# A change to a kernel

A Trainium2 kernel in Tile for eight cores. Each change is traced through the code before it is run; then its result is given, and at the end why.

## The inputs

From the reference program:

~~~python
kernel_name = 'mk_adj_preln_d2_adj_1024_4aee23'
def setup_float32(seed: int = 0):
    np.random.seed(seed)
    _w = jnp.asarray
    def _rec_inputs():
        import jax
        import jax.numpy as jnp
        _gk = jax.random.key(0)
        x = -0.0003929 + 0.9999 * jax.random.normal(jax.random.fold_in(_gk, 1), (32, 512, 1024), jnp.float32)
        _a = jax.random.bernoulli(jax.random.fold_in(_gk, 2), 0.015625, (512, 512))
        _a = jnp.logical_or(_a, jnp.swapaxes(_a, -1, -2))
        _a = jnp.logical_or(_a, jnp.eye(512, dtype=bool))
        _af = _a.astype(jnp.float32)
        _af = _af * jax.random.uniform(jax.random.fold_in(_gk, 3), (512, 512), jnp.float32, 0.05, 0.198159)
        adj = _af
        return x, adj
    x, adj = _rec_inputs()
    def _L0_gnn_setup():
        import jax, jax.numpy as jnp
        import numpy as np
        NEG_SLOPE = 0.01
        key = jax.random.key(0)
        k1, k2, k3, k4, k5 = jax.random.split(key, 5)
        B, C, N, O = (32, 512, 1024, 512)
        x = jax.random.normal(k1, (B, C, N), dtype=jnp.float32)
        wq = jax.random.normal(k2, (C,), dtype=jnp.float32) * (1.0 / np.sqrt(C))
        wk = jax.random.normal(k3, (C,), dtype=jnp.float32) * (1.0 / np.sqrt(C))
        wm = jax.random.normal(k4, (O, C), dtype=jnp.float32) * (1.0 / np.sqrt(C))
        bm = jax.random.normal(k5, (O,), dtype=jnp.float32) * 0.01
        return {'x': x, 'wq': wq, 'wk': wk, 'wm': wm, 'bm': bm}
    _L0_gnn_all = _L0_gnn_setup()
    _L0_gnn_in = {k: v for k, v in _L0_gnn_all.items() if k in ('wq', 'wk', 'bm', )}
    del _L0_gnn_all
    def _L1_gnn_setup():
        import jax, jax.numpy as jnp
        import numpy as np
        DIM = 199
        K_HOP = 3
        def _khop_support(n, k):
            A = np.eye(n, dtype=np.float64)
            idx = np.arange(n)
            A[idx, (idx + 1) % n] = 1.0
            A[(idx + 1) % n, idx] = 1.0
            S = np.linalg.matrix_power(A, k)
            return (S > 0).astype(np.float32)
        key = jax.random.key(0)
        kx, kk = jax.random.split(key)
        batch, n, f = (256, DIM, 1024)
        x = jax.random.normal(kx, (batch, n, f), dtype=jnp.float32)
        support = jnp.asarray(_khop_support(n, K_HOP))
        limit = float(np.sqrt(6.0 / (n + n)))
        kernel = jax.random.uniform(kk, (n, n), minval=-limit, maxval=limit, dtype=jnp.float32)
        bias = jnp.zeros((f,), dtype=jnp.float32)
        return {'x': x, 'support': support, 'kernel': kernel, 'bias': bias}
    _L1_gnn_all = _L1_gnn_setup()
    _L1_gnn_in = {k: v for k, v in _L1_gnn_all.items() if k in ('bias', )}
    del _L1_gnn_all
    return {
        "x": x,
        "adj": adj,
        "L0_gnn_wq": _L0_gnn_in["wq"],
        "L0_gnn_wk": _L0_gnn_in["wk"],
        "L0_gnn_bm": _L0_gnn_in["bm"],
        "L1_gnn_bias": _L1_gnn_in["bias"],
    }
def setup_inputs():
    return {k: jnp.asarray(v).astype(jnp.bfloat16) for k, v in setup_float32(0).items()}
~~~

## The kernel

This version passes the check below.

~~~python
import numpy as np
import concourse.bass as bass
from concourse import mybir
from concourse.libnrt import get_dma_mask_from_physical, logical_to_physical_core_id, PhysicalAddress
from concourse.masks import make_identity
BF = mybir.dt.bfloat16
F32 = mybir.dt.float32
ACT = mybir.ActivationFunctionType
ALU = mybir.AluOpType
AX = mybir.AxisListType
NB = 4
C = 512
N = 1024
P = 128
KC = C // P
NJ = N // P
HB = 512
EPS = 1e-5
def input_shard_spec():
    return {"x": (("core_a", "core_b", "hbm"), None, None)}
def _rank0(arm):
    base = arm.logical - arm.logical % 8
    phys = logical_to_physical_core_id(base, arm.node_id_4, trn_type="TRN2")
    pa = PhysicalAddress.from_phys(phys, node_id=arm.node_id_4)
    return pa, get_dma_mask_from_physical(arm.pa.phys, phys)
def _incs(arm):
    res = {}
    for r in range(1, 8):
        ph = logical_to_physical_core_id(arm.logical + r, arm.node_id_4, trn_type="TRN2")
        res[r] = bin(get_dma_mask_from_physical(ph, arm.pa.phys)).count("1")
    return res
def kernel(tc, ins, outs):
    nc = tc.nc
    x, adj = ins["x"], ins["adj"]
    wq_d, wk_d, bm_d, bias_d = ins["L0_gnn_wq"], ins["L0_gnn_wk"], ins["L0_gnn_bm"], ins["L1_gnn_bias"]
    out = outs[0]
    out_v = out.rearrange("(r b) (m p) n -> b m p r n", r=8, b=NB, m=KC)
    NBD = NB - 1
    stage = [nc.dram_tensor(f"stg{s}", [P, 7, N], BF) for s in range(NBD * KC)]
    groups = [list(range(8))]
    POOL_SP = [mybir.EngineType.Pool, mybir.EngineType.SP]
    with (
        tc.tile_pool(name="const", bufs=1) as cp,
        tc.tile_pool(name="work", bufs=2) as wp,
        tc.tile_pool(name="psum", bufs=2, space=bass.MemoryType.PSUM) as pp,
        tc.manual_schedule(engines={mybir.EngineType.PE}),
    ):
        def big(name, shape=(P, N)):
            return pp.tile(list(shape), F32, name=name, tag="big", bufs=3)
        def small(name, shape, dt=F32):
            return pp.tile(list(shape), dt, name=name, tag="u", bufs=2)
        xts = [wp.tile([P, KC, N], BF, name=f"x{b}", tag="x", bufs=4) for b in range(NB)]
        adj_sb = cp.tile([P, KC, C], BF, name="adj_sb")
        wqk = cp.tile([P, 2, KC], BF, name="wqk")
        bm16 = cp.tile([P, KC], BF, name="bm16")
        bias_bc = cp.tile([P, N], BF, name="bias_bc")
        def load_x(b, c):
            nc.sync.dma_start(out=xts[b][:, c, :], in_=x[b, c * P:(c + 1) * P, :])
        for c in range(KC):
            load_x(0, c)
        nc.sync.dma_start(out=adj_sb[:], in_=adj.rearrange("(k p) m -> p k m", p=P))
        nc.scalar.dma_start(out=wqk[:, 0, :], in_=wq_d.rearrange("(k p) -> p k", p=P))
        nc.scalar.dma_start(out=wqk[:, 1, :], in_=wk_d.rearrange("(k p) -> p k", p=P))
        nc.scalar.dma_start(out=bm16[:], in_=bm_d.rearrange("(k p) -> p k", p=P))
        for b in range(1, NB):
            for c in range(KC):
                load_x(b, c)
        nc.sync.dma_start(out=bias_bc[:], in_=bias_d.rearrange("(o n) -> o n", o=1).broadcast_to([P, N]))
        ident = cp.tile([P, P], BF, name="ident")
        make_identity(nc, ident[:])
        identf = cp.tile([P, P], F32, name="identf")
        make_identity(nc, identf[:])
        ones1 = cp.tile([P, 1], BF, name="ones1")
        nc.vector.memset(ones1[:], 1.0)
        onesf = cp.tile([1, P], F32, name="onesf")
        nc.vector.memset(onesf[:], 1.0)
        nhalf = cp.tile([P, 1], F32, name="nhalf")
        nc.vector.memset(nhalf[:], -0.5)
        sel = cp.tile([2 * NJ, 2 * NJ, P], BF, name="sel")
        nc.gpsimd.memset(sel[:], 0.0)
        nc.gpsimd.affine_select(out=sel[:], in_=sel[:], compare_op=ALU.not_equal, fill=1.0, base=0,
                                pattern=[[-1, 2 * NJ], [0, P]], channel_multiplier=1)
        adjT = cp.tile([P, KC, C], BF, name="adjT")
        def adj_transpose(c):
            pt = small("pt", [P, C], BF)
            for o in range(KC):
                nc.tensor.transpose(pt[:, o * P:(o + 1) * P], adj_sb[:, o, c * P:(c + 1) * P], ident[:])
            if c < 2:
                nc.scalar.copy(adjT[:, c, :], pt[:])
            else:
                nc.vector.tensor_copy(adjT[:, c, :], pt[:])
        bm = cp.tile([P, KC], F32, name="bm")
        W = cp.tile([P, KC, C], BF, name="W")
        def ln_chunk(xc, hc, dve_out=False):
            st = wp.tile([P, 2, 6], F32, name="st", bufs=4)
            mv = wp.tile([P, 2], F32, name="mv", bufs=4)
            for s in range(2):
                nc.vector.bn_stats(st[:, s, :], xc[:, s * HB:(s + 1) * HB])
            nc.vector.bn_aggr(mv[:], st[:])
            ve = wp.tile([P, 1], F32, name="ve", bufs=4)
            nc.vector.tensor_scalar(ve[:], mv[:, 1:2], EPS, None, op0=ALU.add)
            ngm = wp.tile([P, 1], F32, name="ngm", bufs=4)
            nc.vector.tensor_scalar(ngm[:], mv[:, 0:1], -1.0, None, op0=ALU.mult)
            rstd = wp.tile([P, 1], F32, name="rstd", bufs=4)
            nc.gpsimd.tensor_tensor(rstd[:], ve[:], nhalf[:], op=ALU.pow)
            nmr = wp.tile([P, 1], F32, name="nmr", bufs=4)
            nc.gpsimd.tensor_tensor(nmr[:], ngm[:], rstd[:], op=ALU.mult)
            nc.scalar.activation(hc, xc, ACT.Relu, bias=nmr[:], scale=rstd[:])
        S = {}
        def stage_ln1(b):
            h = wp.tile([P, KC, N], BF, name="h")
            for c in range(KC):
                ln_chunk(xts[b][:, c, :], h[:, c, :])
            S["h", b] = h
        def psq_ops(b, order):
            h = S["h", b]
            psq = small("psq", [P, NJ, 2])
            S["psq", b] = psq
            def op(i, j, c):
                nc.tensor.matmul(psq[:, j, :], h[:, c, j * P:(j + 1) * P], wqk[:, :, c],
                                 start=i == 0, stop=i == NJ * KC - 1, skip_group_check=True)
            return [lambda i=i, j=j, c=c: op(i, j, c) for i, (j, c) in enumerate(order)]
        def bcast_half(colsT, j0, s, dst):
            pu = small("pu", [P, HB])
            for q in range(4):
                nc.tensor.matmul(pu[:, q * P:(q + 1) * P], sel[0:colsT.shape[0], j0 + s * 4 + q, :], colsT[:], start=True, stop=True)
            nc.scalar.copy(dst[:, s * HB:(s + 1) * HB], pu[:])
        def chain_ops(b):
            R = {}
            def c1():
                qk = wp.tile([P, NJ, 2], F32, name="qk")
                nc.vector.tensor_copy(qk[:], S["psq", b][:])
                m1 = wp.tile([P, 1], F32, name="m1")
                nc.vector.tensor_reduce(m1[:], qk[:, :, 0], axis=AX.X, op=ALU.max)
                pm = small("pm", [1, P])
                nc.tensor.transpose(pm[:], m1[:], identf[:])
                mx = wp.tile([1, 1], F32, name="mx")
                nc.vector.tensor_reduce(mx[:], pm[:], axis=AX.X, op=ALU.max)
                R["qk"], R["mx"] = qk, mx
            def c2():
                qk = R["qk"]
                pb = small("pb", [P, 1])
                nc.tensor.matmul(pb[:], onesf[:], R["mx"][:], start=True, stop=True)
                qm = wp.tile([P, 1], F32, name="qm")
                nc.vector.tensor_copy(qm[:], pb[:])
                t2m = wp.tile([P, 2 * NJ], F32, name="t2m")
                nc.vector.tensor_scalar(t2m[:, 0:NJ], qk[:, :, 1], qm[:], 0.0, op0=ALU.add, op1=ALU.min)
                nc.vector.tensor_scalar(t2m[:, NJ:2 * NJ], qk[:, :, 1], qm[:], 0.0, op0=ALU.add, op1=ALU.max)
                uv = wp.tile([P, 2 * NJ], F32, name="uv")
                nc.scalar.activation(uv[:, 0:NJ], t2m[:, 0:NJ], ACT.Exp, scale=0.99)
                nc.scalar.activation(uv[:, NJ:], t2m[:, NJ:], ACT.Exp, scale=-0.99)
                dq = wp.tile([P, NJ], F32, name="dq")
                nc.vector.tensor_scalar(dq[:], qk[:, :, 0], qm[:], None, op0=ALU.subtract)
                AC = wp.tile([P, 2, NJ], F32, name="AC")
                nc.scalar.activation(AC[:, 1, :], dq[:], ACT.Exp, scale=0.01)
                nc.scalar.activation(AC[:, 0, :], dq[:], ACT.Exp, scale=1.0)
                R["uv"], R["AC"] = uv, AC
            def c3():
                put = small("put", [2 * NJ, P])
                nc.tensor.transpose(put[:], R["uv"][:], identf[:])
                uvT = wp.tile([2 * NJ, P], BF, name="uvT")
                nc.vector.tensor_copy(uvT[:], put[:])
                R["uvT"] = uvT
                S["uv", b] = (wp.tile([P, N], BF, name="U"), wp.tile([P, N], BF, name="V"), R["AC"])
            def bc(i, s):
                bcast_half(R["uvT"], i * NJ, s, S["uv", b][i])
            return [c1, c2, c3] + [lambda i=i, s=s: bc(i, s) for i in (1, 0) for s in range(2)]
        def g_new(b):
            S["GT", b] = wp.tile([P, NJ, C], BF, name="GT")
        def g_mm(b, pg, jj, i, c):
            nc.tensor.matmul(pg[:, i * C:(i + 1) * C], S["h", b][:, c, (2 * jj + i) * P:(2 * jj + i + 1) * P], adjT[:, c, :], start=c == 0, stop=c == KC - 1)
        def g_out(b, pg, jj):
            nc.scalar.copy(S["GT", b][:, 2 * jj:2 * jj + 2, :], pg[:].rearrange("p (a b) -> p a b", a=2))
        def stage_g(b, side):
            g_new(b)
            k = 0
            for jj in range(NJ // 2):
                pg = big("pg")
                for i in range(2):
                    for c in range(KC):
                        g_mm(b, pg, jj, i, c)
                        for f in side.get(k, ()):
                            f()
                        k += 1
                g_out(b, pg, jj)
        def e_new(b):
            S["E", b] = wp.tile([P, NJ, N], BF, name="E")
        def e_chunk(b, j):
            U, V, AC = S["uv", b]
            E = S["E", b]
            t1 = wp.tile([P, N], BF, name="t1", bufs=3)
            nc.scalar.activation(t1[:], V[:], ACT.Copy, scale=AC[:, 1, j:j + 1])
            t2 = wp.tile([P, N], BF, name="t2", bufs=3)
            nc.vector.tensor_scalar(t2[:], U[:], AC[:, 0, j:j + 1], None, op0=ALU.mult)
            nc.vector.tensor_tensor(E[:, j, :], t1[:], t2[:], op=ALU.max)
        def stage_e(b):
            e_new(b)
            for j in range(NJ):
                e_chunk(b, j)
        def z_ops(b):
            E = S["E", b]
            psz = small("psz", [P, NJ])
            S["psz", b] = psz
            def op(j, m):
                nc.tensor.matmul(psz[:, m:m + 1], E[:, j, m * P:(m + 1) * P], ones1[:],
                                 start=j == 0 and m == 0, stop=j == NJ - 1 and m == NJ - 1, skip_group_check=True)
            return op
        def z_chain(b):
            R = {}
            def z1():
                zc = wp.tile([P, NJ], F32, name="zc")
                nc.vector.reciprocal(zc[:], S["psz", b][:])
                pzt = small("pzt", [NJ, P])
                nc.tensor.transpose(pzt[:], zc[:], identf[:])
                zT = wp.tile([NJ, P], BF, name="zT")
                nc.vector.tensor_copy(zT[:], pzt[:])
                R["zT"] = zT
            def z2():
                zinv = wp.tile([P, N], BF, name="zinv")
                for s in range(2):
                    bcast_half(R["zT"], 0, s, zinv)
                S["zinv", b] = zinv
            return z1, z2
        def agg_mm(b, pa, o, j, s):
            nc.tensor.matmul(pa[:, s * HB:(s + 1) * HB], S["GT", b][:, j, o * P:(o + 1) * P], S["E", b][:, j, s * HB:(s + 1) * HB], start=j == 0, stop=j == NJ - 1)
        def agg_out(b, pa, o):
            xt, h2 = xts[b], S["h2", b]
            t = wp.tile([P, N], BF, name="t")
            nc.vector.tensor_tensor(t[:], pa[:], S["zinv", b][:], op=ALU.mult)
            nc.scalar.activation(t[:], t[:], ACT.Relu, bias=bm[:, o:o + 1], scale=1.0)
            x1 = wp.tile([P, N], BF, name="x1", bufs=2)
            nc.vector.tensor_tensor(x1[:], xt[:, o, :], t[:], op=ALU.add)
            ln_chunk(x1[:], h2[:, o, :])
            nc.gpsimd.tensor_tensor(xt[:, o, :], x1[:], bias_bc[:], op=ALU.add)
        def run_agg(b, nfirst, side):
            S["h2", b] = wp.tile([P, KC, N], BF, name="h2")
            zop = z_ops(b)
            z1, z2 = z_chain(b)
            pas = [big("pa") for _ in range(nfirst)]
            k = 0
            for j in range(NJ):
                for o in range(nfirst):
                    for s in range(2):
                        agg_mm(b, pas[o], o, j, s)
                        if o == 0:
                            for m in range(4 * s, 4 * s + 4):
                                zop(j, m)
                        for f in side.get(k, ()):
                            f()
                        k += 1
            pend = list(enumerate(pas))
            for o in range(nfirst, KC):
                pa = big("pa")
                for j in range(NJ):
                    for s in range(2):
                        agg_mm(b, pa, o, j, s)
                        if o == nfirst and (j, s) == (1, 1):
                            z1()
                        if o == nfirst and (j, s) == (4, 1):
                            z2()
                            for oo, pp_ in pend:
                                agg_out(b, pp_, oo)
                            pend = []
                        for f in side.get(k, ()):
                            f()
                        k += 1
                agg_out(b, pa, o)
        def send(cc, todo, sync):
            for arm in tc.SwitchCoreId(POOL_SP, n=256):
                rank = arm.logical % 8
                if rank == 0:
                    cc.wait_entry_barrier(synchronizes=sync)
                    for y, rounds in todo:
                        b, m = y[1]
                        nc.sync.dma_start(out=out_v[b, m, :, 0, :], in_=y[0][:])
                        for sem, dst, rs in rounds:
                            lo, hi = rs[0], rs[-1] + 1
                            cc.wait_inc(sem, sum(_incs(arm)[r] for r in rs), acquire=[dst(lo, hi)])
                            src = dst(lo, hi)
                            if hi - lo == 1:
                                nc.sync.dma_start(out=out_v[b, m, :, lo, :], in_=src)
                            else:
                                nc.sync.dma_start(out=out_v[b, m, :, lo:hi, :], in_=src)
                else:
                    pa0, mask = _rank0(arm)
                    for y, rounds in todo:
                        for sem, dst, rs in rounds:
                            if rank in rs:
                                cc.remote_dma(dst(rank, rank + 1), y[0][:], remote_sem=sem, pid=pa0.pnc, routing_id=pa0.rid, dma_engine_mask=mask)
        def mid_dst(s):
            def f(lo, hi):
                return stage[s][:, lo - 1, :] if hi - lo == 1 else stage[s][:, lo - 1:hi - 1, :]
            return f
        def l1_mm(b, dst, m, c, s):
            nc.tensor.matmul(dst, W[:, c, m * P:(m + 1) * P], S["h2", b][:, c, s * HB:(s + 1) * HB], start=c == 0, stop=c == KC - 1)
        def stage_l1(b, cc, nsplit):
            todo = []
            for m in range(KC):
                py = big("py")
                for c in range(KC):
                    for s in range(2):
                        l1_mm(b, py[:, s * HB:(s + 1) * HB], m, c, s)
                y = wp.tile([P, N], BF, name="y", bufs=6)
                nc.vector.tensor_tensor(y[:], py[:], xts[b][:, m, :], op=ALU.add)
                s = b * KC + m
                todo.append(((y, (b, m)), [(cc.sems[s], mid_dst(s), range(1, 8))]))
                if len(todo) == KC // nsplit:
                    send(cc, todo, [stage[(b * KC + t[0][1][1])][:] for t in todo])
                    todo = []
        stage_ln1(0)
        for c in range(KC):
            adj_transpose(c)
        g_new(0)
        pq = psq_ops(0, [(j, c) for c in range(KC) for j in range(NJ)])
        pgs = [big("pg") for _ in range(3)]
        for c in range(KC):
            if c == KC - 1:
                for j in range(NJ):
                    pq.pop(0)()
            for jj in range(3):
                for i in range(2):
                    g_mm(0, pgs[jj], jj, i, c)
            if c < KC - 1:
                for j in range(NJ):
                    pq.pop(0)()
        ch = chain_ops(0)
        ch[0]()
        for jj in range(3):
            g_out(0, pgs[jj], jj)
        nc.vector.tensor_copy(bm[:], bm16[:])
        nc.vector.tensor_tensor(W[:], adj_sb[:], adj_sb[:], op=ALU.mult)
        pg = big("pg")
        for i in range(2):
            for c in range(KC):
                g_mm(0, pg, 3, i, c)
            ch[1 + i]()
        for f in ch[3:]:
            f()
        g_out(0, pg, 3)
        stage_e(0)
        with tc.collective(replica_groups=groups, shared_outs=[s[:] for s in stage], sems=NBD * KC) as cc:
            for b in range(NBD):
                stage_ln1(b + 1)
                side = {}
                pq = psq_ops(b + 1, [(j, c) for j in range(NJ) for c in range(KC)])
                for i in range(16):
                    side[24 + i] = [pq[2 * i], pq[2 * i + 1]]
                ch = chain_ops(b + 1)
                side[50] = [ch[0]]
                side[60] = [ch[1]]
                run_agg(b, 2 if b == 0 else 1, side)
                stage_g(b + 1, {6: [ch[2]], 14: [ch[3]], 18: [ch[4]], 22: [ch[5]], 26: [ch[6]]})
                stage_e(b + 1)
                stage_l1(b, cc, 2 if b == NBD - 1 else 1)
        b = NB - 1
        run_agg(b, 1, {})
        ltiles = [wp.tile([P, KC, N], BF, name=f"lx{i}", tag="x", bufs=4) for i in range(3)]
        ltiles.append(wp.tile([P, KC, N], BF, name="lh", tag="h"))
        ltiles.append(wp.tile([P, KC, N], BF, name="lg", tag="GT"))
        le = wp.tile([P, 2, KC, N], BF, name="le", tag="E")
        land = [t[:] for t in ltiles] + [le[:, 0], le[:, 1]]
        with tc.collective(replica_groups=groups, shared_outs=land, sems=7 * KC, stream="last") as cc:
            pys = [big("py") for _ in range(3)]
            dst = {(m, s): pys[m][:, s * HB:(s + 1) * HB] for m in range(3) for s in range(2)}
            for s in range(2):
                dst[3, s] = small("pyh", [P, HB])[:]
            todo = []
            def last_dst(m):
                return lambda lo, hi: land[lo - 1][:, m, :]
            for c in range(KC):
                for m in range(KC):
                    for s in range(2):
                        l1_mm(b, dst[m, s], m, c, s)
                    if c == KC - 1:
                        y = wp.tile([P, N], BF, name="y", bufs=6)
                        if m < 3:
                            nc.vector.tensor_tensor(y[:], pys[m][:], xts[b][:, m, :], op=ALU.add)
                        else:
                            for s in range(2):
                                nc.vector.tensor_tensor(y[:, s * HB:(s + 1) * HB], dst[m, s], xts[b][:, m, s * HB:(s + 1) * HB], op=ALU.add)
                        todo.append(((y, (b, m)), [(cc.sems[m * 7 + r - 1], last_dst(m), [r]) for r in range(1, 8)]))
            send(cc, todo, land)
~~~

## The check

Each version is built for the chip and then run in the instruction-level simulator with its race detector on. The run must end, and the outputs must be finite and agree with the reference within bounds. A version can fail by a data race, a semaphore race, a deadlock, NaN or inf, wrong values, a read of memory that it has not written, or a refusal by the build. The simulator fills memory that was never written with NaN and refuses most reads of bytes that still belong to an earlier tile. Tile gives a tile its slot at its first write; tiles of one tag take their slots in the order in which the code first writes them, while other ready work may be reordered; a deadlock over slots is found when the kernel is built.

## Change 1, to the kernel above

~~~diff
--- before.py
+++ after.py
@@ -43,7 +43,7 @@
         tc.tile_pool(name="const", bufs=1) as cp,
         tc.tile_pool(name="work", bufs=2) as wp,
         tc.tile_pool(name="psum", bufs=2, space=bass.MemoryType.PSUM) as pp,
-        tc.manual_schedule(engines={mybir.EngineType.PE}),
+        tc.manual_schedule(engines={mybir.EngineType.PE, mybir.EngineType.Pool}),
     ):
         def big(name, shape=(P, N)):
             return pp.tile(list(shape), F32, name=name, tag="big", bufs=3)
@@ -228,42 +228,40 @@
             t = wp.tile([P, N], BF, name="t")
             nc.vector.tensor_tensor(t[:], pa[:], S["zinv", b][:], op=ALU.mult)
             nc.scalar.activation(t[:], t[:], ACT.Relu, bias=bm[:, o:o + 1], scale=1.0)
-            x1 = wp.tile([P, N], BF, name="x1", bufs=2)
+            x1 = wp.tile([P, N], BF, name="x1", bufs=4)
             nc.vector.tensor_tensor(x1[:], xt[:, o, :], t[:], op=ALU.add)
             ln_chunk(x1[:], h2[:, o, :])
-            nc.gpsimd.tensor_tensor(xt[:, o, :], x1[:], bias_bc[:], op=ALU.add)
-        def run_agg(b, nfirst, side):
-            S["h2", b] = wp.tile([P, KC, N], BF, name="h2")
-            zop = z_ops(b)
-            z1, z2 = z_chain(b)
-            pas = [big("pa") for _ in range(nfirst)]
-            k = 0
-            for j in range(NJ):
-                for o in range(nfirst):
-                    for s in range(2):
-                        agg_mm(b, pas[o], o, j, s)
-                        if o == 0:
-                            for m in range(4 * s, 4 * s + 4):
-                                zop(j, m)
-                        for f in side.get(k, ()):
-                            f()
-                        k += 1
-            pend = list(enumerate(pas))
-            for o in range(nfirst, KC):
-                pa = big("pa")
-                for j in range(NJ):
-                    for s in range(2):
-                        agg_mm(b, pa, o, j, s)
-                        if o == nfirst and (j, s) == (1, 1):
-                            z1()
-                        if o == nfirst and (j, s) == (4, 1):
-                            z2()
-                            for oo, pp_ in pend:
-                                agg_out(b, pp_, oo)
-                            pend = []
-                        for f in side.get(k, ()):
-                            f()
-                        k += 1
+            S["x1", b, o] = x1
+        def add_bias(b):
+            for o in range(KC):
+                nc.gpsimd.tensor_tensor(xts[b][:, o, :], S["x1", b, o][:], bias_bc[:], op=ALU.add)
+        def agg_chunk(b, o, side):
+            if o == 0:
+                S["h2", b] = wp.tile([P, KC, N], BF, name="h2")
+                S["zop"] = z_ops(b)
+                S["zc", b] = z_chain(b)
+            z1, z2 = S["zc", b]
+            pa = big("pa")
+            k = o * 16
+            order = [(j, s) for j in range(NJ) for s in range(2)]
+            if b == NB - 1 and o == KC - 1:
+                order = [(j, s) for s in range(2) for j in range(NJ)]
+            for i, (j, s) in enumerate(order):
+                agg_mm(b, pa, o, j, s)
+                if o == 0:
+                    for m in range(4 * s, 4 * s + 4):
+                        S["zop"](j, m)
+                if o == 1 and i == 3:
+                    z1()
+                if o == 1 and i == 9:
+                    z2()
+                    agg_out(b, S["pa0"], 0)
+                for f in side.get(k, ()):
+                    f()
+                k += 1
+            if o == 0:
+                S["pa0"] = pa
+            else:
                 agg_out(b, pa, o)
         def send(cc, todo, sync):
             for arm in tc.SwitchCoreId(POOL_SP, n=256):
@@ -293,13 +291,17 @@
             return f
         def l1_mm(b, dst, m, c, s):
             nc.tensor.matmul(dst, W[:, c, m * P:(m + 1) * P], S["h2", b][:, c, s * HB:(s + 1) * HB], start=c == 0, stop=c == KC - 1)
-        def stage_l1(b, cc, nsplit):
+        def stage_l1(b, cc, nsplit, side):
             todo = []
+            k = 0
             for m in range(KC):
                 py = big("py")
                 for c in range(KC):
                     for s in range(2):
                         l1_mm(b, py[:, s * HB:(s + 1) * HB], m, c, s)
+                        for f in side.get(k, ()):
+                            f()
+                        k += 1
                 y = wp.tile([P, N], BF, name="y", bufs=6)
                 nc.vector.tensor_tensor(y[:], py[:], xts[b][:, m, :], op=ALU.add)
                 s = b * KC + m
@@ -307,6 +309,8 @@
                 if len(todo) == KC // nsplit:
                     send(cc, todo, [stage[(b * KC + t[0][1][1])][:] for t in todo])
                     todo = []
+        def chain_full(b, ch, at):
+            return {k: [f] for k, f in zip(at, ch)}
         stage_ln1(0)
         for c in range(KC):
             adj_transpose(c)
@@ -334,26 +338,40 @@
             for c in range(KC):
                 g_mm(0, pg, 3, i, c)
             ch[1 + i]()
-        for f in ch[3:]:
-            f()
         g_out(0, pg, 3)
+        ch[3]()
+        ch[4]()
+        stage_ln1(1)
+        pq = psq_ops(1, [(j, c) for j in range(NJ) for c in range(KC)])
+        side = {i: [pq[i]] for i in range(32)}
+        side[0] = [ch[5], pq[0]]
+        side[2] = [ch[6], pq[2]]
         stage_e(0)
+        stage_g(1, side)
         with tc.collective(replica_groups=groups, shared_outs=[s[:] for s in stage], sems=NBD * KC) as cc:
             for b in range(NBD):
-                stage_ln1(b + 1)
+                nb = b + 1
+                ch = chain_ops(nb)
+                side = {k: [f] for k, f in zip((3, 8, 16, 30, 33, 36, 39), ch)}
+                if b + 2 < NB:
+                    stage_ln1(b + 2)
+                for o in range(0, KC):
+                    agg_chunk(b, o, side)
+                add_bias(b)
+                stage_e(nb)
                 side = {}
-                pq = psq_ops(b + 1, [(j, c) for j in range(NJ) for c in range(KC)])
-                for i in range(16):
-                    side[24 + i] = [pq[2 * i], pq[2 * i + 1]]
-                ch = chain_ops(b + 1)
-                side[50] = [ch[0]]
-                side[60] = [ch[1]]
-                run_agg(b, 2 if b == 0 else 1, side)
-                stage_g(b + 1, {6: [ch[2]], 14: [ch[3]], 18: [ch[4]], 22: [ch[5]], 26: [ch[6]]})
-                stage_e(b + 1)
-                stage_l1(b, cc, 2 if b == NBD - 1 else 1)
+                if b + 2 < NB:
+                    pq = psq_ops(b + 2, [(j, c) for j in range(NJ) for c in range(KC)])
+                    side = {i: [pq[i]] for i in range(32)}
+                    stage_g(b + 2, {})
+                if b == NBD - 1:
+                    for o in range(2):
+                        agg_chunk(NB - 1, o, {})
+                stage_l1(b, cc, 2 if b == NBD - 1 else 1, side)
         b = NB - 1
-        run_agg(b, 1, {})
+        for o in range(2, KC):
+            agg_chunk(b, o, {})
+        add_bias(b)
         ltiles = [wp.tile([P, KC, N], BF, name=f"lx{i}", tag="x", bufs=4) for i in range(3)]
         ltiles.append(wp.tile([P, KC, N], BF, name="lh", tag="h"))
         ltiles.append(wp.tile([P, KC, N], BF, name="lg", tag="GT"))
~~~

### Trace

**Step 1. The hunks in order.**
- `manual_schedule(engines={PE, Pool})`: Pool instructions now keep written order. This covers identity setup, `rstd`/`nmr`, the bias add and Pool's part of the sends.
- `agg_out`: `x1` goes from 2 to 4 buffers (+4 KiB per partition). The bias add moves into `add_bias(b)`, which reads `S["x1", b, o]`.
- `run_agg` becomes `agg_chunk(b, o, side)`. Tags `big` and `u` are touched, with `S["zop"]`, `S["zc", b]`, `S["pa0"]` and `k = o * 16`. For b=3, o=3 the order is half-major.
- `stage_l1` gains `side` and a counter. `chain_full` is defined but never called.
- Prologue: `for f in ch[3:]` is removed. `ch[3]()` and `ch[4]()` remain, `ch[5]` and `ch[6]` move into `side`, and `stage_ln1(1)`, `psq_ops(1)` and `stage_g(1, side)` are added around `stage_e(0)`.
- Main loop: the LN and G stages run one batch further ahead. Chunks 0 and 1 of batch 3 precede `stage_l1(2)`. The tail runs chunks 2 and 3, then `add_bias(3)`.

**Step 2. Pool in written order.** Could a Pool instruction wait for something that needs a later Pool instruction? In trip b=0 the Pool order is LN of batch 2, the four LN pairs of `agg_out`, `add_bias(0)`, then the send. `add_bias(0)` needs the four `x1` tiles, which come from DVE, and the WAR on `xts[0]`, whose last reader is the `x1` add. Both are earlier in the code. The `rstd` and `nmr` tiles have 4 slots and are freed by the activation of their own chunk. No cycle shows here.

**Step 3. `x1` lifetime.** Does any fifth `x1` get written before the first is released? Batch 0 writes four, and `add_bias(0)` reads all four before batch 1 writes its first. For b=3, chunks 0 and 1 follow `add_bias(2)`, chunks 2 and 3 follow `stage_l1(2)`, and `add_bias(3)` is last. At most four are live. `stage_l1(b)` reads `xts[b]` after `add_bias(b)` in every case, so the bias is in. The line `bufs=4` closes it. Space: the large tiles sum to about 180 KiB against the 208 KiB or so that the Trainium skill's SBUF page gives as usable, so 4 KiB more is no issue.

**Step 4. `big`, 3 slots of two banks.** Chunk 0 takes `pa0`, held until i=9 of chunk 1. Chunk 1 takes a second slot and chunk 2 a third, which leaves room. `z2()` and `agg_out(b, S["pa0"], 0)` come before chunk 1's own `agg_out`. For b=3, `pa0` is already consumed when `stage_l1(2)` begins. The reversed `order` in the last chunk keeps `start=j == 0` first in each half, and each half of 512 fp32 is its own bank, so `first_mm` in one does not clear bits of the other.

**Step 5. `u`, 2 slots, one loop trip.** On entry to trip 0, `psq(1)` holds one slot. At k=0 `psz(0)` takes the other. At k=3 `c1` copies `psq(1)` out, which frees its slot before `pm` is written. At k=8 `pb` and at k=16 `put` use that same slot. At i=3 of chunk 1 `z1` reads `psz`, then `pzt` is written. At i=9 come two `pu` tiles, and at k=30, 33, 36, 39 come the four broadcasts. Never more than two are live. In `stage_l1` the psq sides are indexed 0..31, and its counter runs 4·4·2 = 32, so all 32 fire. `psq(2)` is then held only across `stage_l1(0)`, which uses `big` alone.

**Step 6. Other two-slot tags.** h(b+2) reuses the slot of h(b), whose readers `psq_ops(b)` and the `g_mm` calls for batch b come earlier. GT(2) is written after batch 0's aggregation. E(1) has its own slot, and E(2) reuses E(0) after batch 0's aggregation. h2(3) takes h2(1)'s slot after `stage_l1(1)`. All are ordered in the code.

**Step 7. Loop chains against `stage_e(nb)`.** Do all seven links run before E reads U and V? The keys are `(3, 8, 16, 30, 33, 36, 39)`. Chunks 0 to 2 cover k=0..47, so the seventh link has fired before `stage_e(nb)` is called. This is complete for nb = 1, 2 and 3.

**Step 8. The prologue chain against `stage_e(0)`.** The same question applies to batch 0. `chain_ops` returns `[c1, c2, c3] + [... for i in (1, 0) for s in range(2)]`. So:
- `ch[3]` is bc(1,0) and `ch[4]` is bc(1,1).
- `ch[5]` is bc(0,0) and `ch[6]` is bc(0,1).

`bc` writes `S["uv", b][i]`, and `c3` sets that tuple as `(U, V, AC)`. Index 1 is V and index 0 is U. So `ch[3]()` and `ch[4]()` fill only the two halves of V(0).

The remaining two are placed by `side[0] = [ch[5], pq[0]]` and `side[2] = [ch[6], pq[2]]`. A side function runs only when `stage_g` reaches `for f in side.get(k, ())`. The calls are written `stage_e(0)` first, `stage_g(1, side)` second.

`e_chunk(0, 0)` therefore emits `nc.vector.tensor_scalar(t2[:], U[:], AC[:, 0, j:j + 1], ...)` while nothing has written U(0). Trip j=4 and trip j=7 do the same. All eight reads of U(0) precede both writers in the code.

**Step 9. Could something still order the writer before the reader?** Dependencies are drawn from the access history as instructions are traced. A read traced before a write gives a write-after-read edge, with the write behind the read, not the other way. No earlier batch exists that could have put valid data in that tag: batch 0 is the first use of tag `U`. Free scheduling on DVE cannot move a writer ahead of its traced reader. The tile also has no slot at the time of the read, since a slot comes at the first write. The removed `for f in ch[3:]` was the block that completed U before `stage_e(0)`.

**Step 10. Consequence.** The unwritten U(0) would feed t2, then E(0), the normaliser and all of batch 0's output. Even if the read were let through, its bytes are NaN fill or undefined. The fault is met at that read, before any aggregation or send. The exact refusal text depends on builder code not printed here.

**Step 11. Remaining places.** The semaphores and destinations in `send` are unchanged, as are the land tiles. `xts[0]` to `xts[2]`, `h`, `GT` and `E` are last read before the land tiles reuse their slots. Each new operand keeps its engine; Pool touches only SBUF (`xts`, `x1`, `bias_bc`).

**Step 12. Weighing.** Steps 2 to 7 close. Step 8 is certain on every schedule and on every core: U(0) is read eight times before its first write. Forecast: the version is expected to fail as a read of memory that was never written. NaN, or a builder complaint about a tile with no slot, is the less likely way for the same fault to surface.

Verdict before the run: it reads memory that it has not written, or goes out of bounds (chance of passing: 3 in 100).

### Result

The version read memory that it had not written, or went out of bounds.

~~~text
concourse.bass_interp.WorkerFailure: Worker process crashed during simulation: 1 (exit code 1), 2 (exit code 1), 3 (exit code 1), 4 (exit code 1), 5 (exit code 1), 6 (exit code 1), 7 (exit code 1), 8 (exit code 1)
Worker 1 raised RuntimeError: Attempt to read data for sbuf tensor U_341 (id: 58) accessed memory that's uninitialized
(The other workers' errors are in this exception's `raised`, and on stderr.)
~~~

## Trying a fix

Step 8 found it: U_341, the tile that worker 1 read uninitialized, is most likely U(0), read by stage_e(0) before ch[5] and ch[6] fill it inside stage_g(1, side). Swapping the two calls supplies both writers first and keeps the change's interleaving of those broadcasts.

~~~diff
--- before.py
+++ after.py
@@ -347,6 +347,6 @@
         side[0] = [ch[5], pq[0]]
         side[2] = [ch[6], pq[2]]
+        stage_g(1, side)
         stage_e(0)
-        stage_g(1, side)
         with tc.collective(replica_groups=groups, shared_outs=[s[:] for s in stage], sems=NBD * KC) as cc:
             for b in range(NBD):
~~~

Keys 0 and 2 lie among the 32 steps of stage_g(1, side), so both halves of U(0) are written before the eight chunks read them, and E(0) is still complete before agg_chunk(0, 0). Tag u holds psq(1) and one pu at most; no tile is added. The remaining risk is a fault that the early stop hid, such as Pool's written order around the sends; no cycle shows there, so a pass is likely. Chance of passing: 87 in 100.

The patched version passed the check.

The pass confirms that calling `stage_g(1, side)` before `stage_e(0)` cures the fault; the patched version was not run on a chip. The interleaved broadcasts stay; the patch gives up only the traced place of `stage_e(0)` ahead of `stage_g(1, side)`. The forecast's "psq(1) and one pu at most" is too narrow: before `pq[0]` writes psq(1), the `pu` tiles of `ch[4]` and `ch[5]` can both be live, still within two slots.

## Why change 1 failed

The deciding rule is the check's: most reads of memory that was never written are refused, the `tensor_scalar` read of U(0) here among them. Dependencies follow the traced accesses, so a writer traced later cannot be ordered ahead of the read. Before the change, `for f in ch[3:]` protected these lines by tracing both U broadcasts ahead of `stage_e(0)`.

A chip (not run) would be harmed: U would hold whatever bytes were left there, and through E and the normaliser batch 0's output would be wrong.

The trace in hindsight. Steps 8 and 9 decide the case, and their conclusion holds. Step 9 speaks only of scheduling on DVE, which is the reader's engine; both writers of U are the `nc.scalar.copy` in `bcast_half`, on ScalarE. The dependency argument is the same across the two engines. One detail of step 5 is too narrow: psq(2) is not held only across `stage_l1(0)`, but stays live until `c1` copies it out at k=3 of the next trip, as that step itself describes for psq(1). Recounted, these agree with the code: eight reads of U(0), two writers, 32 side keys in `stage_l1`, seven chain keys ending at 39 within k=0..47, and at most four live `x1` tiles.

The result settles step 10's doubt about the form of the refusal: the simulation had begun, and the simulator refused the read. Step 9's remark that the tile has no slot at the read rests on the stated slot rule, and the message does not confirm it. The trace named no second fault, and the patched version passed without showing one.

To carry over. When a change defers producers into callbacks of a later stage, list which tile each callback writes and compare the position where it fires with the first consumer call; here a chain listed V before U, so running only its first broadcasts left U empty.
